# A change to a kernel

A Trainium2 kernel in Tile for eight cores. Each change is traced through the code before it is run; then its result is given, and at the end why.

## The inputs

From the reference program:

~~~python
kernel_name = 'mk_adaln_ffn_d2_seqx_r4_0bfec2'
~~~

The reference program's inputs, by name, type and shape, before any split over the cores:

~~~text
x: bfloat16 [64, 64, 1024]
cond_128: bfloat16 [64, 128]
fside_S_0: bfloat16 [64]
L0_cond_weight: bfloat16 [64, 16, 9]
L0_cond_c_weight: bfloat16 [64, 128]
L0_ffn_base_w: bfloat16 [1024, 1024]
L0_ffn_base_b: bfloat16 [1024]
L0_ffn_A: bfloat16 [64, 1024]
L0_ffn_B: bfloat16 [16, 1024, 64]
L0_ffn_router_w: bfloat16 [16, 1024]
L1_cond_W0: bfloat16 [128, 128]
L1_cond_b0: bfloat16 [128]
L1_cond_W1: bfloat16 [128, 128]
L1_cond_b1: bfloat16 [128]
L1_cond_W2: bfloat16 [128, 8]
L1_cond_b2: bfloat16 [8]
L1_cond_weight: bfloat16 [8, 64, 64, 1]
L1_cond_bias_k: bfloat16 [8, 64]
L1_ffn_base_W: bfloat16 [1024, 1024]
L1_ffn_gate_W: bfloat16 [28, 1024]
L1_ffn_lora_A: bfloat16 [28, 8, 1024]
L1_ffn_lora_B: bfloat16 [28, 1024, 8]
~~~

## The kernel

This version passes the check below.

~~~python
from concourse import bass, mybir
from concourse.libnrt import PhysicalAddress, get_dma_mask_from_physical, logical_to_physical_core_id
BF = mybir.dt.bfloat16
F32 = mybir.dt.float32
ALU = mybir.AluOpType
ACT = mybir.ActivationFunctionType
AX = mybir.AxisListType
CORES = ("core_a", "core_b", "hbm")
def input_shard_spec():
    return {
        "x": (CORES, None, None),
        "cond_128": (CORES, None),
        "L0_ffn_base_w": (CORES, None),
        "L0_ffn_A": (CORES, None),
        "L0_ffn_router_w": (CORES, None),
        "L0_ffn_B": (CORES, None, None),
        "L1_ffn_base_W": (CORES, None),
        "L1_ffn_gate_W": (None, CORES),
        "L1_ffn_lora_A": (None, None, CORES),
        "L1_ffn_lora_B": (None, CORES, None),
    }
def kernel(tc, ins, outs):
    nc = tc.nc
    out = outs[0]
    NT = 4
    with (
        nc.allow_low_precision("bf16 activations"),
        nc.allow_non_contiguous_dma("small strided loads"),
        tc.tile_pool(name="const", bufs=1) as cp,
        tc.tile_pool(name="work", bufs=2) as wp,
        tc.tile_pool(name="dr", bufs=2, space=bass.MemoryType.DRAM) as dp,
        tc.tile_pool(name="acc", bufs=4, space=bass.MemoryType.PSUM) as accp,
        tc.tile_pool(name="tp", bufs=2, space=bass.MemoryType.PSUM) as tpp,
        tc.tile_pool(name="sm", bufs=2, space=bass.MemoryType.PSUM) as smp,
    ):
        def acc():
            return accp.tile([128, 512], F32, tag="acc", name="acc")
        def tpb():
            return tpp.tile([128, 1024], BF, tag="tp", name="tpb")
        def sm():
            return smp.tile([128, 512], F32, tag="sm", name="smp")
        def accb():
            return accp.tile([128, 1024], BF, tag="acc", name="accb")
        def ct(shape, dt, name):
            return cp.tile(shape, dt, name=name, tag=name)
        xp = [ct([128, 1032], BF, f"xp{t}") for t in range(NT)]
        cw = ct([64, 144], BF, "cw")
        cwp = ct([64, 23, 16], BF, "cwp")
        nw = cp.tile([128, 1024], BF, name="nw", tag="n2k", bufs=4)
        nar = cp.tile([10, 1024], BF, name="nar", tag="n2k", bufs=4)
        nB = cp.tile([128, 2, 512], BF, name="nB", tag="n2k", bufs=4)
        nW = cp.tile([128, 1024], BF, name="nW", tag="n2k", bufs=4)
        nla = ct([112, 2, 128], BF, "nla")
        ng_ = ct([28, 128], BF, "ng")
        nlb = ct([128, 28, 8], BF, "nlb")
        cnat = ct([8, 128], BF, "cnat")
        ccw = ct([64, 128], BF, "ccw")
        fsb = ct([128, 64], BF, "fsb")
        w0 = ct([128, 128], BF, "w0")
        w1 = ct([128, 128], BF, "w1")
        w2 = ct([128, 8], BF, "w2")
        b0 = ct([128, 1], BF, "b0")
        b1 = ct([128, 1], BF, "b1")
        b2 = ct([8, 8], BF, "b2")
        bk = ct([8, 64], BF, "bk")
        wd = ct([128, 4, 64], BF, "wd")
        wd2 = ct([128, 4, 2, 64], BF, "wd2")
        bbb = ct([128, 1024], BF, "bbb")
        T = ct([128, 2, 8, 64], BF, "T")
        ident = ct([128, 128], BF, "ident")
        i64 = ct([128, 64], BF, "i64")
        m16 = ct([128, 16], BF, "m16")
        mg8 = ct([128, 8], BF, "mg8")
        sel = ct([8, 4, 2, 64], BF, "sel")
        Sx = [ct([128, 8, 130], BF, f"Sx{t}") for t in range(NT)]
        BD = ct([128, 4, 128], BF, "BD")
        wz = ct([128, 128], BF, "wz")
        dum = ct([1, 8], BF, "dum")
        W1 = ct([128, 8, 1104], BF, "W1")
        W2 = ct([128, 8, 1024], BF, "W2")
        W3 = ct([128, 8, 1532], BF, "W3")
        S1 = ct([128, 1104], BF, "S1")
        S2 = ct([128, 1024], BF, "S2")
        S3 = ct([128, 1532], BF, "S3")
        OG = [ct([128, 7, 1024], BF, f"OG{t}") for t in range(NT)]
        xc = {t: cp.tile([128, 1032], BF, name=f"xc{t}", tag=f"ot{t - 2}") for t in (2, 3)}
        xq = {t: cp.tile([128, 8, 130], BF, name=f"xq{t}", tag=f"ot{t}") for t in (2, 3)}
        xD = {t: dp.tile([8, 128, 130], BF, name=f"xD{t}", tag="xD") for t in (2, 3)}
        st = {}
        E = mybir.EngineType
        with tc.collective(
            replica_groups=[list(range(8))],
            shared_outs=[W1[:], W2[:], W3[:], *[o[:] for o in OG]],
            sems=17,
        ) as cc, tc.manual_schedule(engines={E.PE, E.DVE, E.Activation, E.Pool, E.SP}):
            xf = ins["x"].rearrange("n c l -> (n c) l")
            la = ins["L1_ffn_lora_A"].rearrange("e r d -> (e r) d")
            def ldx(eng, t):
                eng.dma_start(out=xp[t][:, 4:1028], in_=xf[t * 128:(t + 1) * 128, :])
            nc.sync.dma_start(out=nw[:], in_=ins["L0_ffn_base_w"][:, :])
            nc.sync.dma_start(out=nar[0:8, :], in_=ins["L0_ffn_A"][:, :])
            ldx(nc.sync, 0)
            nc.sync.dma_start(out=nar[8:10, :], in_=ins["L0_ffn_router_w"][:, :])
            nc.sync.dma_start(out=cw[:], in_=ins["L0_cond_weight"].rearrange("o c k -> o (c k)"))
            ldx(nc.sync, 1)
            nc.sync.dma_start(
                out=nB[:], in_=ins["L0_ffn_B"].rearrange("e (p i) r -> p e (i r)", i=8))
            nc.sync.dma_start(out=w0[:], in_=ins["L1_cond_W0"][:, :])
            nc.sync.dma_start(out=b0[:], in_=ins["L1_cond_b0"][:].unsqueeze(1))
            nc.sync.dma_start(out=w1[:], in_=ins["L1_cond_W1"][:, :])
            nc.sync.dma_start(out=b1[:], in_=ins["L1_cond_b1"][:].unsqueeze(1))
            nc.gpsimd.memset(ident[:], 0.0)
            nc.gpsimd.affine_select(
                out=ident[:], in_=ident[:], compare_op=ALU.not_equal, fill=1.0, base=0,
                pattern=[[-1, 128]], channel_multiplier=1)
            nc.gpsimd.dma_start(out=cnat[:], in_=ins["cond_128"][:, :])
            nc.gpsimd.dma_start(out=ccw[:], in_=ins["L0_cond_c_weight"][:, :])
            nc.gpsimd.dma_start(out=fsb[:], in_=ins["fside_S_0"][:].partition_broadcast(128))
            nc.vector.memset(wz[:], 0.0)
            nc.vector.memset(dum[:], 0.0)
            nc.vector.memset(cwp[:], 0.0)
            for z in (xp[0], xp[1], xc[2], xc[3]):
                nc.vector.memset(z[:, 0:4], 0.0)
                nc.vector.memset(z[:, 1028:1032], 0.0)
            for t in (2, 3):
                nc.vector.memset(xq[t][:, :, 129:130], 0.0)
            nc.vector.memset(BD[:], 0.0)
            nc.vector.tensor_tensor(out=i64[:], in0=ident[:, 0:64], in1=ident[:, 64:128], op=ALU.add)
            nc.vector.reduce_sum(out=m16[:], in_=ident[:].rearrange("p (g c) -> p c g", c=16), axis=AX.X)
            nc.vector.reduce_sum(out=mg8[:], in_=ident[:].rearrange("p (g c) -> p g c", c=16), axis=AX.X)
            nc.scalar.activation(out=dum[:], in_=dum[:], func=ACT.Gelu)
            pz = sm()
            for i in range(26):
                nc.tensor.matmul(pz[:, 0:128], lhsT=wz[:], rhs=wz[:], start=True, stop=True)
            nwv = nw[:].rearrange("o (j p) -> o p j", p=8)
            narv = nar[:].rearrange("o (j p) -> o p j", p=8)
            S1v = S1[:].rearrange("j (p f) -> j p f", p=8)
            p1 = [accb(), accb()]
            for p in range(8):
                nc.tensor.transpose(p1[p // 4][:, p % 4 * 128:(p % 4 + 1) * 128], nwv[:, 7 - p, :], ident[:])
            p1b = tpb()
            for p in range(8):
                nc.tensor.transpose(p1b[:, p * 10:(p + 1) * 10], narv[:, 7 - p, :], ident[0:10, 0:10])
            nc.scalar.copy(out=S1v[:, 0:4, 0:128], in_=p1[0][:, 0:512].rearrange("j (p f) -> j p f", p=4))
            nc.vector.tensor_copy(out=S1v[:, 4:8, 0:128], in_=p1[1][:, 0:512].rearrange("j (p f) -> j p f", p=4))
            nc.vector.tensor_copy(out=S1v[:, :, 128:138], in_=p1b[:, 0:80].rearrange("j (p f) -> j p f", p=8))
            nc.vector.tensor_copy(out=cwp[:, 7:16, :], in_=cw[:].rearrange("o (c k) -> o k c", k=9))
            for h in range(2):
                lo, hi = h * 552, (h + 1) * 552
                inc = cc.remote_dma_broadcast_einops(
                    W1[:, :, lo:hi], S1[:, lo:hi], remote_sem=cc.sems[h], repeat="R p f -> S p R f")
                cc.wait_inc(cc.sems[h], inc, acquire=[W1[:, :, lo:hi]])
            xg = ins["x"].rearrange("n (g c) l -> c (n g) l", g=4)
            for t in (2, 3):
                nc.gpsimd.dma_start(out=xc[t][:, 4:1028], in_=xg[:, 8 * t:8 * t + 8, :])
            nc.gpsimd.dma_start(out=w2[:], in_=ins["L1_cond_W2"][:, :])
            nc.gpsimd.dma_start(out=b2[:], in_=ins["L1_cond_b2"][:].partition_broadcast(8))
            nc.gpsimd.dma_start(out=bk[:], in_=ins["L1_cond_bias_k"][:, :])
            nc.gpsimd.memset(sel[:], 1.0)
            nc.gpsimd.affine_select(
                out=sel[:], in_=sel[:], compare_op=ALU.is_equal, fill=0.0, base=0,
                pattern=[[-2, 4], [-1, 2], [0, 64]], channel_multiplier=1)
            nc.gpsimd.memset(S3[96:128, 1276:1532], 0.0)
            nB2 = cp.tile([128, 8, 128], BF, name="nB2", tag="n2k", bufs=4)
            nc.gpsimd.tensor_copy(out=nB2[:].rearrange("p i (e r) -> p i e r", e=2),
                                  in_=nB[:].rearrange("p e (i r) -> p i e r", i=8))
            def toeplitz():
                pT = tpb()
                for u in range(16):
                    nc.tensor.transpose(
                        pT[:, u * 64:(u + 1) * 64], cwp[:, u:u + 8, :].rearrange("o u c -> o (u c)"), ident[0:64, 0:64])
                nc.vector.tensor_copy(out=T[:].rearrange("p b u o -> p (b u o)"), in_=pT[:])
            def late_loads():
                nc.gpsimd.dma_start(out=bbb[:], in_=ins["L0_ffn_base_b"][:].partition_broadcast(128))
                nc.gpsimd.dma_start(
                    out=wd[:], in_=ins["L1_cond_weight"].rearrange("(h k) o i u -> (k o) h (i u)", k=2))
                nc.gpsimd.dma_start(out=nW[:], in_=ins["L1_ffn_base_W"][:, :])
                for t in (2, 3):
                    nc.gpsimd.tensor_copy(
                        out=xq[t][:, :, 0:129], in_=xc[t][:].rearrange("p (j q) -> p q j", q=8))
                    nc.sync.dma_start(out=xD[t][:].rearrange("q p j -> p q j"), in_=xq[t][:])
                nc.gpsimd.dma_start(out=nla[:], in_=la.rearrange("(q p) d -> p q d", q=2))
                nc.gpsimd.dma_start(out=ng_[:], in_=ins["L1_ffn_gate_W"][:, :])
                nc.gpsimd.dma_start(out=nlb[:], in_=ins["L1_ffn_lora_B"].rearrange("e o r -> o e r"))
                for t in (2, 3):
                    xd = xD[t][:]
                    nc.sync.dma_start(
                        out=Sx[t][:].rearrange("p e j -> p (e j)"),
                        in_=bass.AP(xd.tensor, xd.offset, [[1040, 128], [1, 1040]]))
                ldx(nc.sync, 2)
                ldx(nc.sync, 3)
            def shard2():
                p2 = accb()
                for i in range(8):
                    nc.tensor.transpose(p2[:, i * 128:(i + 1) * 128], nB2[:, i, :], ident[:])
                S2v = S2[:].rearrange("k (o i) -> k i o", i=8)
                p2v = p2[:].rearrange("k (i o) -> k i o", i=8)
                nc.scalar.mul(out=S2v, in_=p2v, mul=0.5)
                inc = cc.remote_dma_broadcast_einops(W2[:], S2[:], remote_sem=cc.sems[2], repeat="R p f -> S p R f")
                cc.wait_inc(cc.sems[2], inc, acquire=[W2[:]])
            def send_w3(k, lo, hi):
                inc = cc.remote_dma_broadcast_einops(
                    W3[:, :, lo:hi], S3[:, lo:hi], remote_sem=cc.sems[k], repeat="R p f -> S p R f")
                cc.wait_inc(cc.sems[k], inc, acquire=[W3[:, :, lo:hi]])
            def shard3a():
                p3 = tpb()
                for c in range(8):
                    nc.tensor.transpose(p3[:, c * 128:(c + 1) * 128], nW[:, c * 128:(c + 1) * 128], ident[:])
                nc.scalar.copy(out=S3[:, 0:1024], in_=p3[:])
                send_w3(3, 0, 1024)
            def shard3b():
                p3b = tpb()
                nlv = nlb[:].rearrange("o e r -> o (e r)")
                for q in range(2):
                    nc.tensor.transpose(p3b[:, q * 112:(q + 1) * 112], nla[:, q, :], ident[0:112, 0:112])
                nc.tensor.transpose(p3b[:, 224:252], ng_[:], ident[0:28, 0:28])
                for q in range(2):
                    nc.tensor.transpose(
                        p3b[0:112, 256 + q * 128:256 + (q + 1) * 128], nlv[:, q * 112:(q + 1) * 112], ident[:])
                nc.vector.tensor_copy(out=S3[:, 1024:1276], in_=p3b[:, 0:252])
                nc.vector.tensor_scalar_mul(out=S3[0:112, 1276:1532], in0=p3b[0:112, 256:512], scalar1=2.0)
                send_w3(4, 1024, 1532)
            cT = ct([128, 72], BF, "cT")
            ctxb = ct([128, 8, 64], F32, "ctxb")
            def ctx():
                pc = smp.tile([128, 1024], BF, tag="sm", name="pc")
                nc.tensor.transpose(pc[:, 0:8], cnat[:], ident[0:8, 0:8])
                nc.tensor.transpose(pc[:, 8:72], ccw[:], ident[0:64, 0:64])
                nc.vector.tensor_copy(out=cT[:], in_=pc[:, 0:72])
            def ctx2():
                px = acc()
                for n in range(8):
                    nc.tensor.matmul(px[:, n * 64:(n + 1) * 64], lhsT=cT[:, n:n + 1].broadcast_to([128, 128]), rhs=cT[:, 8:72], start=True, stop=True)
                nc.vector.tensor_tensor(
                    out=ctxb[:], in0=px[:].rearrange("p (n o) -> p n o", n=8),
                    in1=fsb[:].unsqueeze(1).broadcast_to([128, 8, 64]), op=ALU.add)
            def mlp(i):
                w, b = ((w0, b0), (w1, b1))[i]
                h = cT[:, 0:8] if i == 0 else st["h"]
                ph = sm()
                nc.tensor.matmul(ph[:, 0:8], lhsT=w[:], rhs=h, start=True, stop=True)
                hT_ = ct([128, 8], BF, f"hmlp{i}")
                nc.scalar.activation(out=hT_[:], in_=ph[:, 0:8], func=ACT.Gelu, bias=b[:])
                st["h"] = hT_[:]
            def att_l():
                pa = sm()
                nc.tensor.matmul(pa[0:8, 0:8], lhsT=st["h"], rhs=w2[:], start=True, stop=True)
                al = ct([8, 8], F32, "al")
                nc.vector.tensor_tensor(out=al[:], in0=pa[0:8, 0:8], in1=b2[:], op=ALU.add)
                am = ct([8, 1], F32, "am")
                nc.vector.reduce_max(out=am[:], in_=al[:], axis=AX.X)
                nc.vector.tensor_scalar_mul(out=am[:], in0=am[:], scalar1=-1.0)
                ae = ct([8, 8], F32, "ae")
                asum = ct([8, 1], F32, "asum")
                nc.scalar.activation(out=ae[:], in_=al[:], func=ACT.Exp, bias=am[:], accum_out=asum[:])
                st["ae"] = ae, asum
            def att_s():
                ae, asum = st["ae"]
                nc.vector.reciprocal(out=asum[:], in_=asum[:])
                att = ct([8, 8], BF, "att")
                nc.vector.tensor_scalar_mul(out=att[:], in0=ae[:], scalar1=asum[:])
                st["att"] = att
            aggb = ct([128, 8, 64], F32, "aggb")
            attT = ct([8, 8], BF, "attT")
            D = ct([128, 4, 8, 64], BF, "D")
            def att_t():
                pt = tpb()
                nc.tensor.transpose(pt[0:8, 0:8], st["att"][:], ident[0:8, 0:8])
                nc.vector.tensor_copy(out=attT[:], in_=pt[0:8, 0:8])
            def att_b():
                ps = sm()
                for c in range(4):
                    nc.tensor.matmul(ps[:, c * 8:(c + 1) * 8], lhsT=sel[:, c, :, :].rearrange("k h o -> k (h o)"),
                                     rhs=attT[:], start=True, stop=True)
                pb = acc()
                for n in range(8):
                    nc.tensor.matmul(pb[:, n * 64:(n + 1) * 64], lhsT=attT[:, n:n + 1].broadcast_to([8, 128]), rhs=bk[:], start=True, stop=True)
                attb = ct([128, 4, 8], BF, "attb")
                nc.vector.tensor_copy(out=attb[:], in_=ps[:, 0:32].rearrange("p (c n) -> p c n", c=4))
                nc.scalar.copy(out=aggb[:], in_=pb[:].rearrange("p (n o) -> p n o", n=8))
                st["attb"] = attb
            def mix_d(c):
                nc.gpsimd.tensor_tensor(
                    out=D[:, c, :, :], in0=i64[:].unsqueeze(1).broadcast_to([128, 8, 64]),
                    in1=st["attb"][:, c, :].unsqueeze(2).broadcast_to([128, 8, 64]), op=ALU.mult)
            def mix_w():
                pg = acc()
                for c in range(4):
                    nc.tensor.matmul(pg[:], lhsT=wd2[:, c, :, :].rearrange("p d i -> p (d i)"),
                                     rhs=D[:, c, :, :].rearrange("p n o -> p (n o)"), start=(c == 0), stop=(c == 3))
                pgv = pg[:].rearrange("p (t n o) -> p t n o", t=4, n=2)
                nc.vector.tensor_copy(out=BD[0:64, :, 0:64], in_=pgv[0:64, :, 0, :])
                nc.scalar.copy(out=BD[64:128, :, 64:128], in_=pgv[64:128, :, 1, :])
            xb = [xp[t][:, 4:1028] for t in range(NT)]
            def bias_x(t):
                nc.gpsimd.tensor_tensor(out=xb[t], in0=xb[t], in1=bbb[:], op=ALU.add)
            def copy(fast, dst, src):
                if fast:
                    nc.vector.tensor_copy(out=dst, in_=src)
                else:
                    nc.scalar.copy(out=dst, in_=src)
            hT = [ct([128, 8, 128], BF, f"hT{t}") for t in range(NT)]
            def conv_a(t):
                pq = accb()
                for q in range(8):
                    nc.tensor.transpose(pq[:, q * 128:(q + 1) * 128], xp[t][:, q:q + 1024:8], ident[:])
                xT = wp.tile([128, 8, 8, 16], BF, tag="xT", name="xT")
                pv = pq[:].rearrange("j (q n c) -> j q n c", q=8, n=8)
                xv = xT[:].rearrange("j n q c -> j q n c")
                ed = wp.tile([128, 8, 16], BF, tag="ed", name="ed")
                nc.vector.tensor_tensor(
                    out=ed[:], in0=xp[t][:, 1024:1032].unsqueeze(2).broadcast_to([128, 8, 16]),
                    in1=m16[:].unsqueeze(1).broadcast_to([128, 8, 16]), op=ALU.mult)
                copy(t == 0, xv, pv)
                st["xT", t] = xT
                st["ed", t] = ed
            def conv_b(t):
                xT = st["xT", t]
                pq2 = tpb()
                for n in range(8):
                    nc.tensor.transpose(
                        pq2[:, n * 128:(n + 1) * 128], xT[:, n, :, :].rearrange("j q c -> j (q c)"), ident[:])
                pe = sm()
                nc.tensor.matmul(pe[:, 0:8], lhsT=st["ed", t][:].rearrange("p q c -> p (q c)"), rhs=mg8[:],
                                 start=True, stop=True)
                pv2 = pq2[:].rearrange("p (n j) -> p n j", n=8)
                copy(t < 2, Sx[t][:, :, 0:128], pv2)
                nc.vector.tensor_copy(out=Sx[t][:, :, 128:129], in_=pe[:, 0:8].unsqueeze(2))
            def conv_mm(t):
                for n in range(2):
                    po = acc()
                    for g in range(4):
                        for b in range(2):
                            nc.tensor.matmul(
                                po[:, g * 128:(g + 1) * 128].rearrange("j (p o) -> j p o", p=8),
                                lhsT=Sx[t][:, 4 * n + g, b:b + 128],
                                rhs=T[:, b, :, 16 * g:16 * g + 16], start=(b == 0), stop=(b == 1))
                    nc.vector.tensor_tensor(
                        out=hT[t][:, :, n * 64:(n + 1) * 64].rearrange("j p (g o) -> j g p o", g=4),
                        in0=po[:].rearrange("j (g p o) -> j g p o", g=4, p=8),
                        in1=ctxb[:, 2 * t + n, :].rearrange("j (g o) -> j g o", g=4).unsqueeze(2)
                        .broadcast_to([128, 4, 8, 16]),
                        op=ALU.add)
            W1v = W1[:].rearrange("j r (p f) -> j r p f", p=8)
            x1 = [cp.tile([128, 1024], BF, name=f"x1{t}", tag="n2k", bufs=4) for t in range(NT)]
            yT = [ct([128, 8, 128], BF, f"yT{t}") for t in range(3)]
            ots = [cp.tile([128, 1024], BF, name=f"ot{t}", tag=f"ot{t}") for t in range(NT)]
            def topk_gate(lg, n, eps, out):
                m8 = wp.tile([128, 8], F32, tag="m8", name="m8")
                nc.vector.max(out=m8[:], in_=lg)
                nm = wp.tile([128, 1], F32, tag="nm", name="nm")
                nc.vector.tensor_scalar_mul(out=nm[:], in0=m8[:, 0:1], scalar1=-1.0)
                E = wp.tile([128, n], F32, tag=f"E{n}", name="E")
                Z = wp.tile([128, 1], F32, tag="Z", name="Z")
                Ev = E[:].rearrange("p (a b) -> p a b", b=lg.shape[2]) if len(lg.shape) == 3 else E[:]
                nc.scalar.activation(out=Ev, in_=lg, func=ACT.Exp, bias=nm[:], accum_out=Z[:])
                s = wp.tile([128, 1], F32, tag="s", name="s")
                nc.vector.scalar_tensor_tensor(
                    out=out, in0=lg, scalar=m8[:, 1:2], in1=Ev, op0=ALU.is_ge, op1=ALU.mult, accum_out=s[:])
                if eps:
                    nc.vector.scalar_tensor_tensor(
                        out=s[:], in0=Z[:], scalar=eps, in1=s[:], op0=ALU.mult, op1=ALU.add)
                r = wp.tile([128, 1], F32, tag="r", name="r")
                nc.vector.reciprocal(out=r[:], in_=s[:])
                return r
            def logits0(t):
                ps0 = sm()
                pv = ps0[:, 0:80].rearrange("p (r f) -> p r f", r=8)
                for p in range(8):
                    nc.tensor.matmul(pv, lhsT=hT[t][:, p, :], rhs=W1v[:, :, p, 128:138],
                                     start=(p == 0), stop=(p == 7))
                hid = pv[:, :, 0:8]
                if t < 2:
                    Em = wp.tile([128, 16], F32, tag="Em16", name="Em")
                    r = topk_gate(pv[:, :, 8:10], 16, 1e-6, Em[:].rearrange("p (a b) -> p a b", b=2))
                    hs = wp.tile([128, 64], BF, tag="hs", name="hs")
                    nc.vector.tensor_scalar_mul(
                        out=hs[:].rearrange("p (a b) -> p a b", a=8), in0=hid, scalar1=r[:])
                    P = wp.tile([128, 16, 64], BF, tag="P", name="P", bufs=1)
                    nc.vector.tensor_tensor(
                        out=P[:], in0=hs[:].unsqueeze(1).broadcast_to([128, 16, 64]),
                        in1=Em[:].unsqueeze(2).broadcast_to([128, 16, 64]), op=ALU.mult)
                    st["P", t] = P
                else:
                    hE = wp.tile([128, 144], BF, tag="hE", name="hE")
                    r = topk_gate(pv[:, :, 8:10], 16, 1e-6, hE[:, 128:144].rearrange("p (b a) -> p a b", b=2))
                    for d in range(2):
                        nc.vector.tensor_scalar_mul(
                            out=hE[:, 64 * d:64 * d + 64].rearrange("p (a b) -> p a b", a=8), in0=hid, scalar1=r[:])
                    st["hE", t] = hE
            def spread_p(t):
                hE = st["hE", t]
                pp = tpb()
                nc.tensor.transpose(pp[0:16, 128:256], hE[:, 128:144], ident[:])
                nc.tensor.transpose(pp[:, 0:128], hE[:, 0:128], ident[:])
                eT = wp.tile([16, 128], BF, tag="eT", name="eT")
                nc.vector.tensor_copy(out=eT[:], in_=pp[0:16, 128:256])
                h2 = wp.tile([128, 128], BF, tag="h2", name="h2")
                nc.scalar.copy(out=h2[:], in_=pp[:, 0:128])
                eD = dp.tile([16, 128], BF, tag="eD", name="eD")
                nc.sync.dma_start(out=eD[:], in_=eT[:])
                cb = cp.tile([128, 8, 128], BF, tag="S2" if t == 2 else "S1", name="cb")
                ea = eD[:]
                src = bass.AP(ea.tensor, ea.offset, [[1024, 2], [0, 64], [1, 1024]])
                nc.sync.dma_start(out=cb[:].rearrange("p c m -> p (c m)"), in_=src)
                st["cb", t] = cb, h2
            def mul_p(t):
                cb, h2 = st["cb", t]
                PT = wp.tile([128, 8, 128], BF, tag="PT", name="PT")
                nc.vector.tensor_tensor(
                    out=PT[:], in0=cb[:], in1=h2[:].unsqueeze(1).broadcast_to([128, 8, 128]), op=ALU.mult)
                st["PT", t] = PT
            def base0(t, h, ps):
                if (t, h) not in st:
                    st[t, h] = acc()
                av = st[t, h][:].rearrange("p (r f) -> p r f", r=4)
                for p in ps:
                    nc.tensor.matmul(av, lhsT=hT[t][:, p, :], rhs=W1v[:, 4 * h:4 * h + 4, p, 0:128],
                                     start=(p == 0), stop=False)
            def tr_p(t):
                P = st["P", t]
                pp = tpb()
                for c in range(8):
                    nc.tensor.transpose(pp[:, c * 128:(c + 1) * 128],
                                        P[:, 2 * c:2 * c + 2, :].rearrange("p e r -> p (e r)"), ident[:])
                PT = wp.tile([128, 8, 128], BF, tag="PT", name="PT")
                ppv = pp[:].rearrange("p (c m) -> p c m", c=8)
                nc.scalar.copy(out=PT[:], in_=ppv)
                st["PT", t] = PT
            def delta0(t, h):
                PT, a = st["PT", t], st[t, h]
                for c in range(8):
                    nc.tensor.matmul(a[:], lhsT=PT[:, c, :], rhs=W2[:, c, h * 512:(h + 1) * 512],
                                     start=False, stop=(c == 7))
                nc.vector.tensor_tensor(out=x1[t][:, h * 512:(h + 1) * 512], in0=a[:],
                                        in1=xb[t][:, h * 512:(h + 1) * 512], op=ALU.add)
            def cond1(t):
                y = yT[t % 3]
                for h in range(2):
                    py = acc()
                    for c in range(4):
                        d = 4 * h + c
                        nc.tensor.matmul(py[:, c * 128:(c + 1) * 128], lhsT=x1[t][:, d * 128:(d + 1) * 128],
                                         rhs=BD[:, t, :], start=True, stop=True)
                    nc.vector.tensor_tensor(
                        out=y[:, 4 * h:4 * h + 4, :], in0=py[:].rearrange("p (c m) -> p c m", c=4),
                        in1=aggb[:, 2 * t:2 * t + 2, :].rearrange("p n o -> p (n o)").unsqueeze(1)
                        .broadcast_to([128, 4, 128]), op=ALU.add)
            def logits1(t):
                y = yT[t % 3]
                ps1 = sm()
                for c in range(8):
                    nc.tensor.matmul(ps1[:, 0:252], lhsT=y[:, c, :], rhs=W3[:, c, 1024:1276],
                                     start=(c == 0), stop=(c == 7))
                Em = wp.tile([128, 28], F32, tag="Em28", name="Em")
                r = topk_gate(ps1[:, 224:252], 28, 0.0, Em[:])
                H = wp.tile([128, 28, 8], BF, tag="H", name="H")
                nc.vector.scalar_tensor_tensor(
                    out=H[:], in0=ps1[:, 0:224].rearrange("p (e r) -> p e r", e=28), scalar=r[:],
                    in1=Em[:].unsqueeze(2).broadcast_to([128, 28, 8]), op0=ALU.mult, op1=ALU.mult)
                st["H", t] = H
            def base1(t, i, w, cs=range(8)):
                n = w // 128
                if ("o", t, i) not in st:
                    st["o", t, i] = acc()
                a = st["o", t, i]
                y = yT[t % 3]
                av = a[:, 0:w].rearrange("p (r f) -> p r f", r=n)
                for c in cs:
                    nc.tensor.matmul(av, lhsT=y[:, c, :], rhs=W3[:, n * i:n * i + n, c * 128:(c + 1) * 128],
                                     start=(c == 0), stop=False)
            def tr_h(t):
                H = st["H", t]
                pp = tpb()
                for q in range(2):
                    nc.tensor.transpose(pp[0:112, q * 128:(q + 1) * 128],
                                        H[:, 14 * q:14 * q + 14, :].rearrange("p e r -> p (e r)"), ident[:])
                HT = wp.tile([112, 2, 128], BF, tag="HT", name="HT")
                nc.scalar.copy(out=HT[:], in_=pp[0:112, 0:256].rearrange("p (q m) -> p q m", q=2))
                st["HT", t] = HT
            def lora1(t, i, w):
                n = w // 128
                a, HT = st["o", t, i], st["HT", t]
                av = a[:, 0:w].rearrange("p (r f) -> p r f", r=n)
                for q in range(2):
                    nc.tensor.matmul(
                        av, lhsT=HT[:, q, :], rhs=W3[0:112, n * i:n * i + n, 1276 + q * 128:1276 + (q + 1) * 128],
                        start=False, stop=(q == 1))
                nc.vector.tensor_tensor(out=ots[t][:, w * i:w * i + w], in0=a[:, 0:w],
                                        in1=x1[t][:, w * i:w * i + w], op=ALU.add)
            def out1(t, i, w):
                base1(t, i, w)
                lora1(t, i, w)
            conv_a(0)
            ctx()
            toeplitz()
            conv_a(1)
            ctx2()
            conv_b(0)
            mlp(0)
            shard2()
            late_loads()
            conv_b(1)
            conv_mm(0)
            mlp(1)
            conv_mm(1)
            att_l()
            base0(0, 0, range(4))
            att_s()
            base0(0, 1, range(4))
            att_t()
            base0(1, 0, range(4))
            att_b()
            logits0(0)
            base0(0, 0, range(4, 8))
            base0(0, 1, range(4, 8))
            logits0(1)
            nc.gpsimd.tensor_copy(out=wd2[:], in_=wd[:].unsqueeze(2).broadcast_to([128, 4, 2, 64]))
            bias_x(0)
            mix_d(0)
            mix_d(1)
            base0(1, 0, range(4, 8))
            tr_p(0)
            base0(1, 1, range(8))
            for t in (1, 2, 3):
                bias_x(t)
                if t < 3:
                    mix_d(t + 1)
            delta0(0, 0)
            shard3a()
            tr_p(1)
            delta0(0, 1)
            shard3b()
            conv_mm(2)
            delta0(1, 0)
            logits0(2)
            delta0(1, 1)
            conv_mm(3)
            mix_w()
            spread_p(2)
            cond1(0)
            base0(2, 0, range(8))
            cond1(1)
            base0(2, 1, range(8))
            mul_p(2)
            logits1(0)
            delta0(2, 0)
            delta0(2, 1)
            tr_h(0)
            logits0(3)
            logits1(1)
            cond1(2)
            out1(0, 0, 512)
            spread_p(3)
            out1(0, 1, 512)
            base0(3, 0, range(8))
            logits1(2)
            base0(3, 1, range(4))
            tr_h(1)
            base0(3, 1, range(4, 8))
            out1(1, 0, 512)
            mul_p(3)
            out1(1, 1, 512)
            tr_h(2)
            out1(2, 0, 256)
            delta0(3, 0)
            delta0(3, 1)
            base1(2, 1, 256)
            cond1(3)
            lora1(2, 1, 256)
            base1(2, 2, 256, range(4))
            logits1(3)
            base1(2, 2, 256, range(4, 8))
            lora1(2, 2, 256)
            out1(2, 3, 256)
            base1(3, 0, 256)
            tr_h(3)
            base1(3, 1, 256, range(4))
            lora1(3, 0, 256)
            base1(3, 1, 256, range(4, 8))
            lora1(3, 1, 256)
            out1(3, 2, 256)
            out1(3, 3, 256)
            pieces = [(t, 512 * h, 512) for t in range(2) for h in range(2)]
            pieces += [(t, 256 * i, 256) for t in (2, 3) for i in range(4)]
            pieces = [(t, lo, w, cc.sems[5 + k]) for k, (t, lo, w) in enumerate(pieces)]
            ov = out.rearrange("(r t n) c l -> r t (n c) l", r=8, t=NT)
            ovr = out.rearrange("(r t n) c l -> t (n c) r l", r=8, t=NT)
            def phys(arm, rank):
                return logical_to_physical_core_id(arm.logical - arm.logical % 8 + rank, arm.node_id_4)
            for arm in tc.SwitchCoreId([mybir.EngineType.Pool, mybir.EngineType.SP], n=256):
                rank = arm.logical % 8
                root = phys(arm, 0)
                if rank:
                    pa = PhysicalAddress.from_phys(root, node_id=arm.node_id_4)
                    for t, lo, w, sem in pieces:
                        cc.remote_dma(
                            OG[t][:, rank - 1, lo:lo + w], ots[t][:, lo:lo + w], remote_sem=sem,
                            pid=pa.pnc, routing_id=pa.rid,
                            dma_engine_mask=get_dma_mask_from_physical(arm.pa.phys, root))
                else:
                    inc = sum(bin(get_dma_mask_from_physical(phys(arm, r), root)).count("1") for r in range(1, 8))
                    for t, lo, w, sem in pieces:
                        nc.sync.dma_start(out=ov[0, t][:, lo:lo + w], in_=ots[t][:, lo:lo + w])
                        cc.wait_inc(sem, inc, acquire=[OG[t][:, :, lo:lo + w]])
                        nc.sync.dma_start(out=ovr[t][:, 1:8, lo:lo + w], in_=OG[t][:, :, lo:lo + w])
~~~

## The check

Each version is built for the chip and then run in the instruction-level simulator with its race detector on. The run must end, and the outputs must be finite and agree with the reference within bounds. A version can fail by a data race, a semaphore race, a deadlock, NaN or inf, wrong values, a read of memory that it has not written, or a refusal by the build. The simulator fills memory that was never written with NaN and refuses most reads of bytes that still belong to an earlier tile. Tile gives a tile its slot at its first write; tiles of one tag take their slots in the order in which the code first writes them, while other ready work may be reordered; a deadlock over slots is found when the kernel is built.

## Change 1, to the kernel above

~~~diff
--- before.py
+++ after.py
@@ -153,6 +153,9 @@
             xg = ins["x"].rearrange("n (g c) l -> c (n g) l", g=4)
             for t in (2, 3):
                 nc.gpsimd.dma_start(out=xc[t][:, 4:1028], in_=xg[:, 8 * t:8 * t + 8, :])
+            nB2 = cp.tile([128, 8, 128], BF, name="nB2", tag="n2k", bufs=4)
+            nc.gpsimd.tensor_copy(out=nB2[:].rearrange("p i (e r) -> p i e r", e=2),
+                                  in_=nB[:].rearrange("p e (i r) -> p i e r", i=8))
             nc.gpsimd.dma_start(out=w2[:], in_=ins["L1_cond_W2"][:, :])
             nc.gpsimd.dma_start(out=b2[:], in_=ins["L1_cond_b2"][:].partition_broadcast(8))
             nc.gpsimd.dma_start(out=bk[:], in_=ins["L1_cond_bias_k"][:, :])
@@ -161,9 +164,6 @@
                 out=sel[:], in_=sel[:], compare_op=ALU.is_equal, fill=0.0, base=0,
                 pattern=[[-2, 4], [-1, 2], [0, 64]], channel_multiplier=1)
             nc.gpsimd.memset(S3[96:128, 1276:1532], 0.0)
-            nB2 = cp.tile([128, 8, 128], BF, name="nB2", tag="n2k", bufs=4)
-            nc.gpsimd.tensor_copy(out=nB2[:].rearrange("p i (e r) -> p i e r", e=2),
-                                  in_=nB[:].rearrange("p e (i r) -> p i e r", i=8))
             def toeplitz():
                 pT = tpb()
                 for u in range(16):
@@ -272,7 +272,7 @@
                 for c in range(4):
                     nc.tensor.matmul(ps[:, c * 8:(c + 1) * 8], lhsT=sel[:, c, :, :].rearrange("k h o -> k (h o)"),
                                      rhs=attT[:], start=True, stop=True)
-                pb = acc()
+                pb = tpp.tile([128, 512], F32, tag="tp", name="pb")
                 for n in range(8):
                     nc.tensor.matmul(pb[:, n * 64:(n + 1) * 64], lhsT=attT[:, n:n + 1].broadcast_to([8, 128]), rhs=bk[:], start=True, stop=True)
                 attb = ct([128, 4, 8], BF, "attb")
@@ -376,7 +376,7 @@
                     hs = wp.tile([128, 64], BF, tag="hs", name="hs")
                     nc.vector.tensor_scalar_mul(
                         out=hs[:].rearrange("p (a b) -> p a b", a=8), in0=hid, scalar1=r[:])
-                    P = wp.tile([128, 16, 64], BF, tag="P", name="P", bufs=1)
+                    P = wp.tile([128, 16, 64], BF, tag="P", name="P")
                     nc.vector.tensor_tensor(
                         out=P[:], in0=hs[:].unsqueeze(1).broadcast_to([128, 16, 64]),
                         in1=Em[:].unsqueeze(2).broadcast_to([128, 16, 64]), op=ALU.mult)
@@ -497,31 +497,32 @@
             conv_a(1)
             ctx2()
             conv_b(0)
+            conv_b(1)
+            shard2()
             mlp(0)
-            shard2()
+            conv_mm(0)
             late_loads()
-            conv_b(1)
-            conv_mm(0)
             mlp(1)
             conv_mm(1)
+            base0(0, 0, range(4))
+            base0(0, 1, range(4))
+            base0(1, 0, range(4))
             att_l()
-            base0(0, 0, range(4))
-            att_s()
-            base0(0, 1, range(4))
-            att_t()
-            base0(1, 0, range(4))
-            att_b()
+            base0(1, 1, range(4))
             logits0(0)
             base0(0, 0, range(4, 8))
+            att_s()
+            logits0(1)
             base0(0, 1, range(4, 8))
-            logits0(1)
+            att_t()
             nc.gpsimd.tensor_copy(out=wd2[:], in_=wd[:].unsqueeze(2).broadcast_to([128, 4, 2, 64]))
             bias_x(0)
+            base0(1, 0, range(4, 8))
+            att_b()
             mix_d(0)
             mix_d(1)
-            base0(1, 0, range(4, 8))
             tr_p(0)
-            base0(1, 1, range(8))
+            base0(1, 1, range(4, 8))
             for t in (1, 2, 3):
                 bias_x(t)
                 if t < 3:
~~~

### Trace

1. Hunks in order.
   - The `nB2` allocation and its Pool `tensor_copy` move ahead of the `w2`, `b2`, `bk` loads and the `sel` ops (tag `n2k`, 4 slots).
   - `pb` in `att_b` moves from tag `acc` to an F32 [128,512] tile of tag `tp`.
   - `P` drops `bufs=1` and inherits 2.
   - The call order changes: `conv_b(1)` and `shard2` come earlier, `conv_mm(0)` precedes `late_loads`, `att_l/s/t/b` come later, and `base0(1,1)` is split into `range(4)` and `range(4, 8)`.

2. `n2k` order. First writes before: nw, nar, nB, nB2, nW, x1[0..3]. After the move `nB2` is still fourth, because `nW` is written only in `late_loads`. `nW` takes the slot of `nw`, whose last readers are the first eight transposes. x1[0..3] follow nar, nB, nB2, nW. Does x1[3] need `nW` free? `shard3a` transposes it before `delta0(3, 0)`. Could the Pool copy block on something behind it? It reads `nB`, loaded on the SP queue with no dependence on Pool. Closed.

3. `pb` legality. 512 F32 is 2048 bytes, one bank, and [128,1024] BF is also 2048 bytes. Bank total remains 4+2+2=8. The eight matmuls into `pb` each have `start=True, stop=True` on disjoint 64-column pieces. The Trainium skill's PSUM page says the first-matmul flag clears bits and not data, so earlier pieces survive. The reader is `nc.scalar.copy(out=aggb...)`, allowed from PSUM.

4. `tp` slots: p1b, pT, pq2(0), pq2(1), pt, pb, pp(0), p3, pp(1), p3b. `pt` waits for the `Sx[0]` copy's read of pq2(0); `pb` waits for pq2(1), read by `copy(t < 2, ...)` on DVE. pp(0) waits for `attT` to be copied from `pt`; p3 waits for the ACT copy of `pb`. All those readers are queued earlier and do not depend on the waiting PE instruction.

5. `acc` slots: is there a deadlock with four accumulators held? Sequence: p1[0], p1[1], pq(0), pq(1), px, p2, po×4, then (0,0), (0,1), (1,0), (1,1). The four po tiles are released by DVE adds in `conv_mm(0)` and `conv_mm(1)`, earlier in the code. From `base0(1, 1, range(4))` to `delta0(0, 0)` the calls are logits0 (sm), att_s, att_t (tp), the `wd2` copy, bias_x, att_b (sm, tp), mix_d, tr_p (tp), base0. None calls `acc()`. With the old `pb = acc()` a fifth tile would have been demanded; the retagging removes it. The next `acc()` is in `conv_mm(2)`, after both delta0(0,*); its second follows the release of (0,1). Then (1,0) and (1,1) drain before conv_mm(3). Closed.

6. `P`. P(1) is written by DVE in `logits0(1)`, while P(0) is read by `tr_p(0)` on PE, after `att_t` and `att_b`. `attT` is copied on DVE after `logits0(1)`. With one slot, DVE would wait for `tr_p(0)`, PE would wait at `att_b` for `attT`, and `attT` would sit behind DVE: a cycle. Two slots open it.

7. `sm` slots: pe(1), ph(0), ph(1), pa, ps0(0), ps0(1), ps. ps0(0) is freed by hs and the gate on DVE, which wait for ACT `Exp`. On ACT, att_l's Exp comes first and needs only `al` and `am`, queued earlier on DVE. `ps` waits for ps0(0), whose release needs nothing from `att_s`, `att_t` or `att_b`. Closed.

8. Space, in bytes per partition padded to 32.
   - xp 8320, cw and cwp 1024, n2k 8192: 17536.
   - nla through bk 2624: 20160. wd through sel 7104: 27264.
   - Sx 8320, BD/wz/dum 1312: 36896.
   - W1 17664, W2 16384, W3 24512: 95456. S1, S2, S3 7328: 102784.
   - OG 57344: 160128. ot0..3 at 2080 each: 168448.
   - cT, ctxb, hmlp, attention tiles, aggb, D, attb 8672: 177120. hT 8192, yT 6144: 191456.
   - work with one P 15616: 207072. The second P adds 2048: 209120.
   The Trainium skill's SBUF page gives 224−16 KiB, about 208 KiB, leaving about 3,700. It fits, though narrowly.

9. Data order of moved calls. `conv_b(1)` reads xT and ed from `conv_a(1)`, already traced. `shard2` reads nB2, written earlier; its broadcast still follows W1's and precedes W3's, semaphore 2 unchanged. `mlp(1)` reads `st["h"]` from `mlp(0)`. `att_s` follows `att_l`, `att_t` follows `att_s`, and `mix_d(0)` follows `att_b`, so `st["attb"]` exists and is written. `wd2` is filled after `wd` is loaded, before `mix_w`. `sel`, `b2`, `bk` still precede their readers in the trace.

10. Split `base0(1,1)`: p=0 in the first call has `start=True`, and 4..7 add with `start=False`. The interleaved groups have separate banks, so no flag clears another. `(t, h) not in st` keeps the same tile. W1's acquire precedes it.

11. The riskiest changes are the four held accumulators and P(1) ahead of `att_t`; they close on `pb = tpp.tile(...)` and the two-slot `P`. The remaining risk is the margin of about 3,700 bytes. No fault was found, so a pass is expected.

Verdict before the run: it passes the check (chance of passing: 88 in 100).

### Result

The version passed the check.

## Why change 1 passed

A near version deadlocked:

~~~text
concourse.bass_interp.DeadlockException: Deadlock detected!
Tile P_536 (needed by I-537, InstTensorTensor from kernel.py::380) is waiting for a slot of tag 'P' (without tag= or offset=, a tile's tag is its name) of pool 'work' (bufs=1); all of that tag's slots are held by P_503.
If the tiles on a line above must be live at the same time, raise bufs= for their tag or give some of them another tag.
Core 0, ins I-544, InstTensorCopy from kernel.py::269 deadlocked waiting for instruction I-537, InstTensorTensor from kernel.py::380 to start in instruction I-544
[cut]
~~~

From that version to this one:

~~~diff
--- before.py
+++ after.py
@@ -377,5 +377,5 @@
                     nc.vector.tensor_scalar_mul(
                         out=hs[:].rearrange("p (a b) -> p a b", a=8), in0=hid, scalar1=r[:])
-                    P = wp.tile([128, 16, 64], BF, tag="P", name="P", bufs=1)
+                    P = wp.tile([128, 16, 64], BF, tag="P", name="P")
                     nc.vector.tensor_tensor(
                         out=P[:], in0=hs[:].unsqueeze(1).broadcast_to([128, 16, 64]),
~~~

The easiest place to break is `P` in `logits0`. The new order calls `logits0(1)` before `att_t()`, while `tr_p(0)`, the reader of the first `P`, comes after `att_b()`.

With `bufs=1`, the second `P` write on the Vector engine waits for `tr_p(0)` on the Tensor engine. That engine must first pass `att_b`, whose matmuls read `attT`. The Vector copy into `attT` sits behind the waiting `P` write, which closes a cycle.

The near version's message shows two of these waits: P_536, needed by I-537, waits for tag `P`, held by P_503, and the `InstTensorCopy` I-544 waits for I-537 to start. The hunk headers place the `attT` copy at line 269 and the `P` write at line 380, so I-544 is that copy and I-537 is that write; the part through `tr_p(0)` and `att_b` follows from the code. `P = wp.tile([128, 16, 64], BF, tag="P", name="P")` takes two slots from the pool, so the second write needs no release.

The rule is one of slots and in-order queues, and comes from the message and the code. The earlier kernel kept `bufs=1` safely because its `att_t()` and `att_b()` preceded both `logits0` calls. The four open accumulators are covered by `pb = tpp.tile(...)`, which asks for no fifth `acc` slot; the old tag in this order was not run.

On a chip. No chip run of this version is shown, and a pass in the simulator leaves that open.

The trace in hindsight. The forecast was right, by the real cause. Step 6 decided it: it derived the cycle through the second `P`, `tr_p(0)`, `att_b` and `attT`, of which the near version's message prints the wait for the `P` slot and the `attT` copy's wait behind it. Step 8 recounts to 209120 bytes of about 208 KiB, leaving about 3,700; the result settles that the version fits. It also settles that the orders in steps 4, 5 and 7 close no slot cycle in this version. Step 5's statement that the old `pb = acc()` would demand a fifth tile follows from the four held `acc` tiles, but that variant was not run.

To carry over. When calls are reordered so that a second tile of a tag is written before the first one's reader, count that tag's slots, and check whether the reader's queue first needs something queued behind the waiting write.
